# A change to a kernel

A Trainium2 kernel in raw Bass. Each change is traced through the code before it is run; then its result is given, and at the end why.

## The inputs

From the reference program:

~~~python
kernel_name = 'mk_cond_resid_d4_seqx_r2_ed1a04'
~~~

The reference program's inputs, by name, type and shape:

~~~text
x: float32 [2, 2048, 512]
itok_B_0_2: int32 [2]
condB_zX: float32 [2]
condB_zY: float32 [2]
condB_zR: float32 [2]
itok_B_0_6: int32 [2]
condB_tauraws: float32 [2]
cond_256: float32 [2, 128]
condB_bn2: float32 [2]
cond_1024: float32 [2, 512]
L0_cond_W1: float32 [512, 128]
L0_cond_b1: float32 [128]
L0_cond_v: float32 [128]
L2_cond_down_w: float32 [8, 512, 128]
L2_cond_down_b: float32 [8, 128]
L2_cond_up_w: float32 [8, 128, 512]
L2_cond_up_b: float32 [8, 512]
L2_cond_ln_g: float32 [8, 512]
L2_cond_ln_b: float32 [8, 512]
L3_cond_tau_ctx: float32 []
L3_cond_Wg: float32 [512, 1024]
L3_cond_bg: float32 [512]
L3_cond_Wn1: float32 [128, 512]
L3_cond_bn1: float32 [128]
L3_cond_Wsoma: float32 [512, 512]
L3_cond_bsoma: float32 [512]
L3_cond_Wtemp: float32 [512, 512]
L3_cond_btemp: float32 [512]
L3_cond_Wout: float32 [512, 512]
L3_cond_gamma: float32 [512]
L3_cond_beta: float32 [512]
~~~

## The kernel

This version passes the check below. Parts that the changes do not touch are left out, as marked.

~~~python
import math
from contextlib import ExitStack
import concourse.bass as bass
from concourse import mybir
F32 = mybir.dt.float32
F32R = mybir.dt.float32r
I32 = mybir.dt.int32
ALU = mybir.AluOpType
ACT = mybir.ActivationFunctionType
AX = mybir.AxisListType
P = 128
B, T, E = 2, 2048, 512
# ... lines 13 to 16 left out
GN = GT * P
NG = NT // GT
GROUPS = B * NG
LAST = GROUPS - 1
# ... lines 21 to 27 left out
def build_program(nc, x, xT, ptype, zx, zy, zr, profile, tau_raws, wn2, bn2, blend, w1, b1, v,
# ... lines 29 to 31 left out
    with ctx:
        def sb(name, shape, dt=F32, stack=ctx):
            return stack.enter_context(nc.sbuf_tensor(name, shape, dt))
        def sem(name):
            return ctx.enter_context(nc.semaphore(name))
# ... lines 37 to 66 left out
        xr = sb("xr", [P, 2, GT, E])
# ... lines 68 to 98 left out
        with s2:
            def sb2(name, shape, dt=F32):
                return sb(name, shape, dt, s2)
            x2b0 = sb2("x2b0", [P, GT, E])
# ... lines 103 to 111 left out
            wo_h = sb2("wo_h", [P, KE, E], F32R)
            wo_st, wo_l = staged("wo_l", [P, KE, E], s2)
            th = sb2("th", [P, KE, GN], F32R)
            tl = sb2("tl", [P, KE, GN], F32R)
            x2b1 = sb2("x2b1", [P, GT, E])
            xh = sb2("xh", [P, KE, GN], F32R)
            xl = sb2("xl", [P, KE, GN], F32R)
            hb1 = sb2("hb1", [P, GN])
            wn2_rep = sb2("wn2_rep", [P, 2, P])
        z = nar
        x3f = soma
        y_t = tr[:].rearrange("p i d n -> p (i d) n")
        hb = (hb0, hb1)
        junk = hb0[:]
        pairs = ((xh, xl), (th, tl))
        def x3_pair(g):
            return pairs[g % 2]
        def x2_of(q):
            return xr[:, q] if q < 2 else (x2b0, x2b1)[q % 2][:]
        def trace_pair(g):
            return pairs[(g + 1) % 2]
        def product_pair(g):
            return pairs[g % 2]
        x2T_mm = sem("x2T_mm")
        x2T_ev = sem("x2T_ev")
        row_add = sem("row_add")
        shift_add = [sem(f"shift_add{i}") for i in range(2)]
        down_mm = sem("down_mm")
        z_act = sem("z_act")
        up_mm = sem("up_mm")
        y_add = sem("y_add")
        ln_nmu = sem("ln_nmu")
        ln_ss = sem("ln_ss")
        ln_p = sem("ln_p")
        ln_rs = sem("ln_rs")
        ln_w = sem("ln_w")
        x3_done = sem("x3_done")
        x3T_mm = sem("x3T_mm")
        x3T_hi = sem("x3T_hi")
        x3T_lo = sem("x3T_lo")
        n1_mm = sem("n1_mm")
        n1_act = sem("n1_act")
        mod_mm = sem("mod_mm")
        mod_sig = sem("mod_sig")
        mod_half = sem("mod_half")
        pre_mm = sem("pre_mm")
        ctx_mm = sem("ctx_mm")
        ctx_scan = sem("ctx_scan")
        pre_add = sem("pre_add")
# ... lines 161 to 199 left out
        with s1:
# ... lines 201 to 206 left out
            xts = sb1("xts", [P, 3, KE, GN])
# ... lines 208 to 226 left out
            zin = sb1("zin", [P, B, NT])
            zout = sb1("zout", [P, B, NT])
            rnorm = sb1("rnorm", [P, B, NT])
            typ_i = sb1("typ_i", [P, B], I32)
            typ = sb1("typ", [P, B])
            sel = sb1("sel", [P, 3, B])
            coef = sb1("coef", [P, 5, B])
            cnt = sb1("cnt", [P, B, NT])
            ZX, ZY, NEG_ZR, MID = 0, 1, 3, 4
            tmask = uw[:, 1, 0:B * P].rearrange("p (b l) -> p b l", b=B)
            bmask = dw[:, 1].rearrange("p k a -> p (k a)").rearrange("p (b c d) -> p b c d", b=B, c=NT)
            early = xr[:, 1].rearrange("p g e -> p (g e)")
            hidden_m = early[:, 0:384].rearrange("p (m l) -> p m l", m=3)
            hidden_b = early[:, 384:1152].rearrange("p (m c d) -> p m c d", m=3, c=NT)
            counts = early[:, 1152:1200].rearrange("p (m c) -> p m c", m=3)
            row_bu, row_s, row_beta = ln_g_row[:, 0], ln_g_row[:, 1], gamma_row[:]
            as_slot = lambda t: t.rearrange("p (k u) l -> p k (u l)", k=KE)
            as_tiles = lambda t: t.rearrange("p k (u l) -> p (k u) l", u=1)
            xt_slot = [[xts[:, 0], xts[:, 1], xts[:, 2], as_slot(probT[:])],
# ... lines 246 to 252 stand in the diff
            G4, REP = (5, 0), (7, 0)
            TURNED = ((3, 4, 1, 2), (1, 2, 1, 2))
            POOLED = lambda b, c: (3, 4, 0, 6)[c % 4] if b else (3, 4, 7)[c % 3]
            ids_in = sem("ids_in")
            coef_in = sem("coef_in")
            rows_in = sem("rows_in")
            rows_set = sem("rows_set")
            x_in = [[sem(f"x_in{b}{j}") for j in range(NG)] for b in range(B)]
            xt_in = [[sem(f"xt_in{b}{j}") for j in range(NG)] for b in range(B)]
            beside_out = [[sem(f"beside_out{b}{j}") for j in range(NG)] for b in range(B)]
            local_out = [sem(f"local_out{q}") for q in range(GROUPS)]
            x2_in = sem("x2_in")
            before_add = sem("before_add")
            after_add = sem("after_add")
            w_in = [sem(f"w_in{i}") for i in range(3)]
            wn2_set = sem("wn2_set")
            w_hi = sem("w_hi")
            w_lo = sem("w_lo")
            pool_const = sem("pool_const")
            masks_set = sem("masks_set")
            params_set = sem("params_set")
            setup_a = sem("setup_a")
            w1_in = sem("w1_in")
            v_set = sem("v_set")
            hid_mm = sem("hid_mm")
            hid_act = sem("hid_act")
            score_mm = sem("score_mm")
            wlog_set = sem("wlog_set")
            score_use = sem("score_use")
            stat = sem("stat")
            wcol_act = sem("wcol_act")
            wsel_act = sem("wsel_act")
            zsum_mm = sem("zsum_mm")
            blog_set = sem("blog_set")
            bexp_act = sem("bexp_act")
            bx_lo = sem("bx_lo")
            prob_sub = sem("prob_sub")
# ... lines 290 to 308 left out
            with nc.Block() as block:
                def x1_of(n):
                    return xb[:, n // NG, part(n % NG)]
                def beside_rows(b, j, shift):
                    at = GN * j + 1 + shift
                    return beside_dram[b:b + 1, at:at + GN].rearrange("o (c p) e -> p (o c) e", p=P)
                def local_rows(n):
                    b, j = n // NG, n % NG
                    return local_dram[b:b + 1, GN * j:GN * j + GN].rearrange("o (c p) e -> p (o c) e", p=P)
                def beside_landed(eng, b, j):
                    if 0 <= j < NG:
                        eng.wait_ge(beside_out[b][j], 32 if j in (0, NG - 1) else 16)
                @block.sync
                def _(sp):
                    def load_xt(b, j):
                        xT_b = xT[b:b + 1].rearrange("o (k p) t -> p (o k) t", p=P)
                        sp.dma_start(xt_slot[b][j], xT_b[:, :, GN * j:GN * j + GN]).then_inc(xt_in[b][j], 16)
                    def load_x(b, j):
                        x_b = x[b:b + 1].rearrange("o (c p) e -> p (o c) e", p=P)
                        sp.dma_start(xb[:, b, part(j)], x_b[:, part(j)]).then_inc(x_in[b][j], 16)
                    def store_beside(n):
                        b, j = n // NG, n % NG
                        sp.wait_ge(beside_done, n + 1)
                        done = beside_out[b][j]
                        sp.dma_start(beside_rows(b, j, 0), x1_of(n)).then_inc(done, 16)
                        if j == 0:
                            sp.dma_start(beside_dram[b:b + 1, 0], xb[1:2, b, 0]).then_inc(done, 16)
                        elif j == NG - 1:
                            sp.dma_start(beside_dram[b:b + 1, T + 1], xb[P - 2:P - 1, b, NT - 1]).then_inc(done, 16)
                    def store_local(n):
                        sp.wait_ge(local_done, n + 1)
# ... lines 340 to 346 stand in the diff
                            sp.wait_ge(beside_done, GROUPS)
                        else:
                            sp.wait_ge(x3_done, GT * (q - 1))
                        sp.wait_ge(local_out[q], 16)
                        sp.dma_start(x2_of(q), local_rows(q)).then_inc(x2_in, 16)
                    with nc.allow_non_contiguous_dma(reason="small parameters"):
                        sp.dma_start(w1_sb[:], w1.rearrange("(k p) a -> p k a", p=P)).then_inc(w1_in, 16)
                        load_xt(0, 0)
                        sp.dma_start(b1_sb[:], col(b1)).then_inc(w1_in, 16)
                        sp.dma_start(v_sb[:], col(v)).then_inc(w1_in, 16)
                        for dst, src in ((typ_i[:], ptype), (coef[:, 0], zx), (coef[:, 1], zy),
                                         (coef[:, 2], zr)):
                            sp.dma_start(dst, row(src, P)).then_inc(coef_in, 16)
                        sp.dma_start(ids[:], profile.rearrange("(o n) -> o n", o=1)).then_inc(ids_in, 16)
                        for j in range(1, NG):
                            load_xt(0, j)
                        for j in range(NG):
                            load_x(0, j)
                        sp.wait_ge(ids_in, 16)
                        sp.wait_ge(pool_const, 8)
                        for b in range(B):
                            pid = sp.value_load(ids[0:1, b:b + 1], min_val=0, max_val=7)
                            one = bass.ds(pid, 1)
                            sp.dma_start(db_cols[:, b:b + 1], down_b[one, :].rearrange("o p -> p o"))\
                              .then_inc(cols_in, 16)
                            at = slice(2 * Q * b, 2 * Q * b + 1)
                            sp.dma_start(row_bu[at], up_b[one, :]).then_inc(rows_in, 16)
                            sp.dma_start(row_s[at], ln_b[one, :]).then_inc(rows_in, 16)
# ... lines 375 to 381 left out
                        for j in range(NG):
                            load_xt(1, j)
                        for j in range(NG):
                            load_x(1, j)
                        sp.dma_start(wn1_st[:], chunks(wn1)).then_inc(w_in[2], 16)
                    sp.wait_ge(rows_set, S_ROWS)
                    for b in range(B):
                        for i, t in enumerate((row_bu, row_s)):
                            sp.dma_start(rows_dram[b:b + 1, i], t[2 * Q * b:2 * Q * b + 1]).then_inc(rows_out, 16)
                    store_beside(0)
                    sp.wait_ge(rows_out, 16 * 2 * B)
                    sp.dma_start(gamma_row[:], row(gamma, P)).then_inc(rows2_in, 16)
                    for b in range(B):
                        pid = sp.value_load(ids[0:1, b:b + 1], min_val=0, max_val=7)
                        sp.dma_start(ln_g_row[:, b], ln_g[bass.ds(pid, 1), :].broadcast_to([P, E]))\
                          .then_inc(rows2_in, 16)
                    store_beside(1)
                    sp.wait_ge(hid_mm, 2 * NG)
                    sp.dma_start(wg_st[:, 0:KE], chunks(wg)[:, 0:KE]).then_inc(w_in[0], 16)
                    store_beside(2)
# ... lines 402 to 408 stand in the diff
                    store_beside(5)
                    store_local(5)
                    beside_landed(sp, 1, 0)
                    beside_landed(sp, 1, 1)
                    sp.dma_start(ws_st[:], chunks(wsoma)).then_inc(w2_in[0], 16)
                    store_beside(6)
                    store_local(6)
                    sp.wait_ge(pool_mm, B * NT)
                    sp.dma_start(wo_st[:], chunks(wout)).then_inc(w2_in[2], 16)
                    store_beside(7)
                    store_local(7)
                    beside_landed(sp, 1, 2)
                    beside_landed(sp, 1, 3)
                    sp.dma_start(wt_st[:], chunks(wtemp)).then_inc(w2_in[1], 16)
# ... lines 423 to 428 stand in the diff
                            load_x2(g + 3)
                        sp.wait_ge(o_done, GT * g + GT)
                        sp.dma_start(out_v[:, g:g + 1].rearrange("p u c e -> p (u c) e"), xr[:, g % 2])\
                          .then_inc(o_out, 16)
                    for c in range(GT):
                        sp.wait_ge(o_done, GT * LAST + c + 1)
                        sp.dma_start(out_v[:, LAST:LAST + 1, c].rearrange("p u e -> p (u e)"),
                                     xr[:, LAST % 2, c]).then_inc(o_out, 16)
                    sp.wait_ge(o_out, 16 * (GROUPS - 1 + GT))
                @block.gpsimd
                def _(po):
                    n = [0]
                    def step(ins):
                        n[0] += 1
                        ins.then_inc(pool_const, 1)
                    def settle():
                        po.wait_ge(pool_const, n[0])
                    diag = dict(compare_op=ALU.not_equal, fill=1.0)
                    step(po.memset(ln_g_row[:].rearrange("p b e -> p (b e)"), 0.0))
                    step(po.memset(ident[:], 0.0))
# ... lines 449 to 477 left out
                    for r in range(P // Q):
                        quad = slice(Q * r, Q * r + Q)
                        step(po.affine_select(out=rep[quad, 0:3], in_=rep[quad, 0:3], base=0, pattern=[[0, 3], [-1, NT]],
                                              channel_multiplier=1, **diag))
                    assert n[0] == POOL_N, n[0]
                    flat = lambda t: t.rearrange("p g e -> p (g e)")
                    def channels(n):
                        xg = x1_of(n)
                        po.wait_ge(x1_done, GT * (n + 1))
                        if n:
                            po.wait_ge(local_done, n)
                        po.tensor_tensor(side[:, :, 1:E - 1], xg[:, :, 0:E - 2], xg[:, :, 2:E], ALU.add)\
                          .then_inc(chan, 1)
                        po.tensor_scalar(side[:, :, 0:1], xg[:, :, 1:2], 2.0, None, ALU.mult).then_inc(chan, 1)
                        po.tensor_scalar(side[:, :, E - 1:E], xg[:, :, E - 2:E - 1], 2.0, None, ALU.mult)\
                          .then_inc(chan, 1)
                    def add_up_bias(q):
                        if q == 0:
                            po.wait_ge(rows_out, 16 * 2 * B)
                        if q < 2:
                            po.wait_ge(local_done, q + 1)
                        else:
                            po.wait_ge(x2_in, 16 * (q - 1))
                        add_row(q, 0, x2_of(q), row_add)
                    def add_before(q):
                        b, j = q // NG, q % NG
                        po.wait_ge(row_add, 16 * (q + 1))
                        beside_landed(po, b, j - 1)
                        beside_landed(po, b, j)
                        po.dma_start(x2_of(q), beside_rows(b, j, -1), accum_op=ALU.add).then_inc(before_add, 16)
                    def add_after(q):
                        b, j = q // NG, q % NG
                        po.wait_ge(before_add, 16 * (q + 1))
                        beside_landed(po, b, j + 1)
                        po.dma_start(x2_of(q), beside_rows(b, j, 1), accum_op=ALU.add).then_inc(after_add, 16)
                    def weight_low(i, hi, lo, stage):
                        po.wait_ge(w_hi, i + 1)
                        po.tensor_tensor(lo, stage, f32(hi), ALU.subtract).then_inc(w_lo, 1)
                    def weight2_low(n, hi, lo, stage):
                        po.wait_ge(w2_hi, n)
                        po.tensor_tensor(lo, stage, f32(hi), ALU.subtract).then_inc(w2_lo, 1)
                    def add_row(q, i, to, done):
                        b = q // NG
                        po.dma_start(to, rows_dram[b:b + 1, i].rearrange("(p c) e -> p c e", p=1)
                                     .broadcast_to([P, GT, E]), accum_op=ALU.add).then_inc(done, 16)
                    def add_shift(q):
                        po.wait_ge(x3T_mm, KE * q + KE)
                        add_row(q, 1, xr[:, q % 2], shift_add[q % 2])
                    def rstd(ready, ss, eps, rs, n, chain, done, c):
                        po.wait_ge(ready, n + 1)
                        po.tensor_tensor(rs[:, c:c + 1], ss[:, c:c + 1], eps, ALU.add).then_inc(chain, 1)
                        po.wait_ge(chain, n + 1)
                        po.tensor_tensor(rs[:, c:c + 1], rs[:, c:c + 1], NEG_HALF, ALU.pow).then_inc(done, 1)
                    channels(0)
                    add_up_bias(0)
                    channels(1)
                    add_before(0)
                    add_up_bias(1)
                    add_after(0)
                    channels(2)
                    weight_low(0, wn1_h[:], wn1_l[:], wn1_st[:])
                    add_before(1)
                    channels(3)
                    add_after(1)
                    weight_low(1, wg_h[:, 0:KE], wg_l[:, 0:KE], wg_st[:, 0:KE])
                    channels(4)
                    for c in range(GT):
                        rstd(ln_ss, ss_a, EPSILON, rs_a, c, ln_p, ln_rs, c)
# ... lines 546 to 567 stand in the diff
                            rstd(o_ss, ss_o, EPSILON_4, rs_o, GT * g + c, o_p, o_rs, c)
                @block.scalar
                def _(act):
                    def load(dst, src):
                        act.dma_start(dst, src).then_inc(params_in, 16)
                        n_params[0] += 16
                    with nc.allow_non_contiguous_dma(reason="small parameters"):
                        load(taus[:, 0:1], row(tau_ctx, P))
                        load(taus[:, 1:3], row(tau_raws, P))
                        load(wn2_col[:], wn2.rearrange("d p -> p d"))
                        load(bias_n2[:], row(bn2, P))
                        for d in range(2):
                            load(blend_sb[:, d], col(blend[d]))
                        load(bias_g[:], col(bg))
                        load(bias_soma[:], col(bsoma))
                        load(bias_temp[:], col(btemp))
                        load(bias_n1[:], col(bn1))
                    assert n_params[0] == N_PARAMS
                    def tanh(b, j):
                        n = NG * b + j
# ... lines 588 to 612 left out
                            act.wait_ge(prob_sub, NG * b + j + 1)
                            act.activation(prob[:, part(j)], prob[:, part(j)], ACT.Exp).then_inc(prob_act, 1)
                    def sums_raw(b):
                        act.wait_ge(g4_mm, NG * (b + 1))
                        act.activation(g_raw[:], bank[G4[b]][:], ACT.Copy).then_inc(g_cp, 1)
                    def sums_hi(b):
                        act.wait_ge(rep_mm, b + 1)
                        act.activation(g_hl[:, b], bank[REP[b]][:], ACT.Copy).then_inc(g_hi, 1)
                    def bw_evict(b, j):
                        act.wait_ge(bxT_mm, NG * b + j + 1)
                        if b > 0:
                            act.wait_ge(pool_mm, NT * (b - 1) + GT * (j + 1))
                        act.activation(bw_hl[0:64, part(j)].rearrange("k c t -> k (c t)"),
                                       bank[TURNED[b][j]][0:64], ACT.Copy).then_inc(bw_cp, 1)
                    def probT_evict(b, j):
                        act.wait_ge(probT_mm, NG * b + j + 1)
                        act.activation(probT[:, part(j)].rearrange("p c l -> p (c l)"), bank[TURNED[b][j]][:],
                                       ACT.Copy).then_inc(probT_cp, 1)
                    def mix_local(n):
                        b = n // NG
# ... lines 633 to 640 stand in the diff
                        b = n // NG
                        act.wait_ge(mix_v, n + 1)
                        act.wait_ge(chan, 3 * (n + 1))
                        act.activation(x1_of(n), x1_of(n), ACT.Identity, scale=coef[:, ZY, b:b + 1])\
                           .then_inc(beside_done, 1)
                    def x2_evict(q):
                        if q == 0:
                            beside_landed(act, 0, 1)
                        for k in ks:
                            act.wait_ge(x2T_mm, KE * q + k + 1)
                            act.activation(wide[:, k], bank[X2T(q)[k]][:], ACT.Identity,
                                           bias=up_cols[:, q // NG, k:k + 1]).then_inc(x2T_ev, 1)
                    def relu(q):
                        act.wait_ge(down_mm, q + 1)
                        act.activation(z[:], bank[DOWN(q)][:], ACT.Relu, bias=db_cols[:, q // NG:q // NG + 1])\
                           .then_inc(z_act, 1)
                    def ln_moments(q, c):
                        n = GT * q + c + 1
                        act.wait_ge(y_add, n)
                        act.activation(nmu_a[:, c:c + 1], sum_a[:, c:c + 1], ACT.Copy, scale=-1.0 / E)\
# ... lines 661 to 679 left out
                            n = 2 * g + d + 1
                            act.wait_ge(mod_mm, n)
                            act.activation(mod[:, d], bank[MOD[d]][:], ACT.Tanh, bias=bias_n2[:, d:d + 1], scale=0.5)\
                               .then_inc(mod_sig, 1)
                            act.wait_ge(mod_sig, n)
                            act.activation(mod[:, d], mod[:, d], ACT.Identity, bias=ONE, scale=0.5)\
                               .then_inc(mod_half, 1)
                    def keep_ctx(g, k):
                        act.wait_ge(ctx_scan, KE * g + k + 1)
                        act.activation(carry[:, k, 0:1], hb[k % 2][:, GN - 1:GN], ACT.Copy).then_inc(ctx_kept, 1)
                    def sigmoid_gate(g, k):
                        act.wait_ge(pre_add, KE * g + k + 1)
                        act.activation(wgb[:, k % 2], wgb[:, k % 2], ACT.Tanh, bias=bias_g[:, k:k + 1],
                                       scale=0.5)\
                           .then_inc(wg_act, 1)
                    def keep_traces(g, k):
                        act.wait_ge(tr_scan, 2 * (KE * g + k + 1))
                        act.activation(carry[:, k, 1:3], tr[:, k % 2, :, GN - 1], ACT.Copy).then_inc(carried, 1)
                    def trace_hi(g, k):
                        act.wait_ge(blended, KE * g + k + 1)
# ... lines 700 to 706 stand in the diff
                        act.wait_ge(gated, KE * g + k + 1)
                        act.activation(soma[:, k], bank[SOMA[k]][:], ACT.Gelu,
                                       bias=bias_soma[:, k:k + 1]).then_inc(soma_act, 1)
                    def gate(g, k):
                        act.wait_ge(temp_mm, KE * g + k + 1)
                        act.activation(wide[:, k], bank[TEMP[k]][:], ACT.Tanh,
                                       bias=bias_temp[:, k:k + 1], scale=0.5).then_inc(gate_act, 1)
                    def product_hi(g, k):
                        act.wait_ge(prod, KE * g + k + 1)
                        act.activation(product_pair(g)[0][:, k], wide[:, k], ACT.Copy).then_inc(prod_hi, 1)
                    def out_moments(g, c):
                        n = GT * g + c + 1
                        act.wait_ge(out_mm, n)
                        act.activation(hb1[:], bank[OUT[c]][:], ACT.Identity, accum_out=sum_o[:, c:c + 1])\
                           .then_inc(o_sum, 1)
                        act.wait_ge(o_sum, n)
                        act.activation(nmu_o[:, c:c + 1], sum_o[:, c:c + 1], ACT.Copy, scale=-1.0 / E)\
                           .then_inc(o_nmu, 1)
                        act.wait_ge(o_nmu, n)
                        act.activation(junk, bank[OUT[c]][:], ACT.Square, bias=nmu_o[:, c:c + 1],
# ... lines 727 to 793 left out
                    beside_landed(act, 0, 3)
# ... lines 795 to 801 left out
                    for g in range(GROUPS):
# ... lines 803 to 812 left out
                        if g == 0:
                            weight_hi(2, wo_h[:], wo_st[:])
# ... lines 815 to 846 left out
                def _(pe):
                    def hidden(b, j):
# ... lines 849 to 852 left out
                        elif b == 1 and j == 0:
                            pe.wait_ge(hid_act, NG)
                        elif b == 1 and j == 1:
                            pe.wait_ge(g_cp, 1)
                        elif b == 1:
# ... lines 858 to 862 left out
                    def scores(b, j):
# ... lines 864 to 867 left out
                        elif b == 1 and j < 2:
                            pe.wait_ge(probT_cp, 3 + j)
                        elif b == 1:
# ... lines 871 to 913 left out
                    def prob_transposes(b, j):
# ... lines 915 to 917 left out
                        elif j < 2:
# ... lines 919 to 925 left out
                    def pooled(b, c):
# ... lines 927 to 934 left out
                        elif n == 1:
                            pe.wait_ge(probT_cp, 2)
                        elif b == 0 and c >= 3:
                            pe.wait_ge(x1_done, n - 2)
                        elif b and c < 2:
                            pe.wait_ge(x1_done, NT)
                        elif b and c == 2:
                            pe.wait_ge(g_lo, B)
                        elif b and c == 3:
                            pe.wait_ge(norm, B)
                        elif b:
                            pe.wait_ge(x1_done, n - 3)
                        acc = bank[POOLED(b, c)][:]
                        pe.matmul(acc, probT[:, c], xb[:, b, c], start=True, stop=False)
                        pe.matmul(acc, bw_hl[:, c], g_hl[:, b], start=False, stop=True).then_inc(pool_mm, 1)
                    def split3(acc, wh, wl, xh_, xl_, start, stop):
                        pe.matmul(acc, wl, xh_, start=start, stop=False)
                        pe.matmul(acc, wh, xl_, start=False, stop=False)
                        return pe.matmul(acc, wh, xh_, start=False, stop=stop)
                    def by_x3(g, acc, w_h, w_l, off, cols):
                        xh, xl = x3_pair(g)
                        for i in ks:
                            ins = split3(acc, w_h[:, off + i, cols], w_l[:, off + i, cols], xh[:, i], xl[:, i],
                                         i == 0, i == KE - 1)
                        return ins
                    def chunk(k):
                        return slice(P * k, P * k + P)
                    def x2_transposes(q):
                        g = q - 1
                        pe.wait_ge(after_add, 16 * (q + 1))
                        if q == 0:
                            pe.wait_ge(hid_act, B * NG)
                            pe.wait_ge(x1_done, NT)
                        for k in ks:
                            if q == 0 and k >= 2:
                                pe.wait_ge(x2T_ev, k - 1)
                            if g >= 0 and k == 0:
                                pe.wait_ge(mod_sig, 2 * g + 2)
                            if g >= 0 and k == 2:
                                pe.wait_ge(pre_add, KE * g + 2)
                            if g >= 0 and k == 3:
                                pe.wait_ge(ctx_scan, KE * g + 2)
                            for c in range(GT):
                                last = pe.transpose(bank[X2T(q)[k]][:, chunk(c)], x2_of(q)[:, c, chunk(k)], ident[:])
                            last.then_inc(x2T_mm, 1)
                    def down(q):
                        b = q // NG
                        pe.wait_ge(lw_in[b], 32)
                        pe.wait_ge(x2T_ev, KE * q + 3)
                        for k in ks:
                            if k == KE - 1:
                                pe.wait_ge(x2T_ev, KE * q + KE)
# ... lines 987 to 1003 left out
                    def x3_transposes(q):
                        pe.wait_ge(x3_done, GT * q + GT)
                        for k in ks:
                            if q == 0 and k >= 2:
                                pe.wait_ge(x3T_hi, k - 1)
                            for c in range(GT):
                                last = pe.transpose(bank[X3T(q)[k]][:, chunk(c)], xr[:, q % 2, c, chunk(k)], ident[:])
                            last.then_inc(x3T_mm, 1)
                    def front(g):
# ... lines 1013 to 1022 left out
                        for k in ks:
                            if k == 0:
                                pe.wait_ge(x3T_hi, KE * g + 3)
                            elif k == 1:
                                pe.wait_ge(n1_act, g + 1)
                            elif k == 2:
# ... lines 1029 to 1034 left out
                            elif k == 1 and g > 0:
                                pe.wait_ge(o_done, GT * g)
                            elif k == 3:
# ... lines 1038 to 1048 left out
                    def soma_in(g, k, adapted):
# ... lines 1050 to 1053 left out
                        elif k == 1:
                            pe.wait_ge(ctx_scan, KE * g + 3)
                        elif k == 2 and adapted:
                            pe.wait_ge(x2T_ev, KE * (g + 1) + 1)
                        elif k == 2:
                            pe.wait_ge(mod_sig, 2 * g + 2)
                        elif adapted:
# ... lines 1061 to 1077 left out
                    def output(g):
                        ph, pl = product_pair(g)
                        for c in range(GT):
                            for i in ks:
                                if c == 0:
                                    pe.wait_ge(prod_lo, KE * g + i + 1)
                                last = split3(bank[OUT[c]][:], ph[:, i, chunk(c)], pl[:, i, chunk(c)],
                                              wo_h[:, i], wo_l[:, i], i == 0, i == KE - 1)
# ... lines 1086 to 1149 left out
                    for g in range(GROUPS):
# ... lines 1151 to 1167 left out
                def _(ve):
# ... lines 1169 to 1190 left out
                    mask(ve.tensor_tensor(coef[:, MID], coef[:, ZX], coef[:, ZY], ALU.add))
                    settle()
                    mask(ve.tensor_scalar(coef[:, MID], coef[:, MID], -2.0, 1.0, ALU.mult, ALU.add))
                    settle()
                    mask(ve.tensor_tensor(coef[:, MID], coef[:, MID], coef[:, 2], ALU.add))
# ... lines 1196 to 1198 left out
                    mask(ve.tensor_tensor(sel[:, 2], sel[:, 0], sel[:, 1], ALU.add))
                    settle()
                    mask(ve.tensor_scalar(sel[:, 2], sel[:, 2], -1.0, 1.0, ALU.mult, ALU.add))
                    settle()
                    ve.wait_ge(pool_const, POOL_N)
                    for b in range(B):
# ... lines 1205 to 1209 left out
                        for m in (1, 2):
                            for dst, src in kinds:
                                mask(ve.scalar_tensor_tensor(dst, src(m), sel[:, m, b:b + 1], dst,
                                                             ALU.mult, ALU.add))
# ... lines 1214 to 1219 left out
                    def read_scores(b, j):
# ... lines 1221 to 1228 left out
                        ve.tensor_tensor(prob[:, part(j)], acc, tmask[:, one].broadcast_to([P, GT, P]),
                                         ALU.add).then_inc(score_use, 1)
                        ve.wait_ge(score_use, k + 1)
                        link(ve.tensor_reduce(imax[:, b, part(j)], prob[:, part(j)], AX.X, ALU.max), False)
                    def softmax_in(b):
# ... lines 1234 to 1236 left out
                        link(ve.tensor_tensor(blog[:], bmask[:, b], bmax[:, one].broadcast_to([P, NT, NT]), ALU.add))
# ... lines 1238 to 1252 left out
                    def normalise_out(b):
# ... lines 1254 to 1258 left out
                        link(ve.tensor_reduce(zout[:, b], bexp[:], AX.X, ALU.add), False)
                    def normalise(b):
                        ve.wait_ge(prob_act, NG * (b + 1))
                        link(ve.tensor_reduce(zin[:, b], prob[:], AX.X, ALU.add))
                        link(ve.tensor_tensor(zin[:, b], zin[:, b], zout[:, b], ALU.add))
# ... lines 1264 to 1269 left out
                    def x1(b, c):
                        n = NT * b + c
                        ve.wait_ge(pool_mm, n + 1)
                        ve.scalar_tensor_tensor(xb[:, b, c], bank[POOLED(b, c)][:], rnorm[:, b, c:c + 1],
                                                xb[:, b, c], ALU.mult, ALU.add).then_inc(x1_done, 1)
# ... lines 1275 to 1278 left out
                    def stencil(n):
# ... lines 1280 to 1283 left out
                        ve.scalar_tensor_tensor(s, flat(side), coef[:, ZX, b:b + 1], s, ALU.mult, ALU.add)\
                          .then_inc(local_done, 1)
                    def rows():
# ... lines 1287 to 1289 left out
                        made(ve.tensor_tensor(row_s, row_s, row_beta, ALU.add))
# ... lines 1291 to 1301 left out
                    def params_alpha():
                        ve.wait_ge(setup_a, 1)
                        param(ve.tensor_scalar(alpha[:], alpha[:], 1.0, None, ALU.add))
                        param(ve.reciprocal(alpha[:], alpha[:]), False)
                    def params_blend():
                        ve.wait_ge(setup_a, 2)
                        param(ve.tensor_tensor(blend_t[:, 2], blend_w[:, 0], blend_w[:, 1], ALU.add))
# ... lines 1309 to 1316 left out
                    def y_sum(q, c):
                        ve.wait_ge(up_mm, GT * q + c + 1)
                        if q == 0 and c == 0:
                            beside_landed(ve, 0, 2)
                        ve.scalar_tensor_tensor(y_t[:, c], bank[UP(q)[c]][:], 1.0, x2_of(q)[:, c],
                                                ALU.mult, ALU.add, accum_out=sum_a[:, c:c + 1]).then_inc(y_add, 1)
                    def ln_weigh(q, c):
# ... lines 1324 to 1326 left out
                        ve.scalar_tensor_tensor(y_t[:, c], y_t[:, c], nmu_a[:, c:c + 1], ln_g_row[:, q // NG],
                                                ALU.add, ALU.mult).then_inc(ln_w, 1)
                    def ln_apply(q, c):
# ... lines 1330 to 1333 left out
                        ve.scalar_tensor_tensor(xr[:, q % 2, c], y_t[:, c], rs_a[:, c:c + 1], x2_of(q)[:, c],
                                                ALU.mult, ALU.add).then_inc(x3_done, 1)
# ... lines 1336 to 1340 left out
                    def logits(g, k):
# ... lines 1342 to 1346 left out
                        elif not first:
                            ve.wait_ge(ctx_kept, KE * (g - 1) + k + 3)
                        ve.tensor_tensor_scan(h, alpha[:, 0:1].broadcast_to([P, GN]), bank[CTX[k]][:],
                                              0.0 if first else carry[:, k, 0:1], ALU.mult, ALU.add)\
# ... lines 1351 to 1353 left out
                        ve.tensor_tensor(w, bank[PRE[k]][:], h, ALU.add).then_inc(pre_add, 1)
                    def traces(g, k):
# ... lines 1356 to 1358 left out
                        ve.scalar_tensor_tensor(w, w, 1.0, x3f[:, k], ALU.add, ALU.mult).then_inc(gated, 1)
                        ve.wait_ge(gated, KE * g + k + 1)
                        for d in range(2):
                            if k == 0:
                                ve.wait_ge(mod_half, 2 * g + d + 1)
                            ve.scalar_tensor_tensor(t[:, d], w, blend_w[:, d, k:k + 1], mod[:, d],
                                                    ALU.mult, ALU.mult).then_inc(tr_in, 1)
                        if not first:
                            ve.wait_ge(carried, KE * (g - 1) + k + 1)
                        for d in range(2):
                            ve.wait_ge(tr_in, 2 * (KE * g + k) + d + 1)
                            ve.tensor_tensor_scan(t[:, d], alpha[:, 1 + d:2 + d].broadcast_to([P, GN]), t[:, d],
                                                  0.0 if first else carry[:, k, 1 + d:2 + d], ALU.mult, ALU.add)\
                              .then_inc(tr_scan, 1)
                    def blend_traces(g, k):
                        t = tr[:, k % 2]
                        ve.wait_ge(tr_scan, 2 * (KE * g + k + 1))
                        ve.wait_ge(carried, KE * g + k + 1)
                        ve.tensor_tensor(t[:, 1], t[:, 0], t[:, 1], ALU.add).then_inc(blended, 1)
                    def trace_lo(g, k):
# ... lines 1379 to 1385 stand in the diff
                        ve.wait_ge(soma_act, KE * g + k + 1)
                        ve.wait_ge(gate_act, KE * g + k + 1)
                        ve.scalar_tensor_tensor(wide[:, k], wide[:, k], 1.0, soma[:, k], ALU.add, ALU.mult).then_inc(prod, 1)
                    def product_lo(g, k):
                        ph, pl = product_pair(g)
                        ve.wait_ge(prod_hi, KE * g + k + 1)
                        ve.tensor_tensor(pl[:, k], wide[:, k], f32(ph[:, k]), ALU.subtract).then_inc(prod_lo, 1)
                    def out_apply(g, c):
                        t = wgb[:, c % 2]
                        n = GT * g + c + 1
                        if c == 0:
                            ve.wait_ge(shift_add[g % 2], 16 * (g // 2 + 1))
                        ve.wait_ge(o_ss, n)
                        ve.scalar_tensor_tensor(t, bank[OUT[c]][:], nmu_o[:, c:c + 1], gamma_row[:],
                                                ALU.add, ALU.mult).then_inc(o_w, 1)
                        ve.wait_ge(o_w, n)
                        ve.wait_ge(o_rs, n)
                        ve.scalar_tensor_tensor(xr[:, g % 2, c], t, rs_o[:, c:c + 1], xr[:, g % 2, c],
                                                ALU.mult, ALU.add).then_inc(o_done, 1)
                    read_scores(0, 0)
# ... lines 1406 to 1479 left out
                    for g in range(GROUPS):
# ... lines 1481 to 1567 left out
~~~

## The check

Each version is built for the chip and then run in the instruction-level simulator with its race detector on. The run must end, and the outputs must be finite and agree with the reference within bounds. A version can fail by a data race, a semaphore race, a deadlock, NaN or inf, wrong values, a read of memory that it has not written, or a refusal by the build. The simulator fills memory that was never written with NaN and refuses most reads of bytes that still belong to an earlier tile.

## Change 1, to the kernel above

~~~diff
--- before.py
+++ after.py
@@ -246,7 +246,9 @@
                        [wg_raw[:, 0:KE], wg_raw[:, KE:], wg_st[:, 0:KE], wg_st[:, KE:]]]
             side = as_tiles(xts[:, 2])
             def local_of(n):
-                return xr[:, n] if n < 2 else as_tiles(xts[:, n % 2])
+                if n < 2:
+                    return xr[:, n]
+                return (as_tiles(xts[:, 0]), as_tiles(xts[:, 1]), x2b0[:])[(n - 2) % 3]
             HID = ((0, 1, 0, 1), (0, 5, 0, 5))
             SCORE = ((2, 3, 2, 3), (1, 2, 1, 2))
             COLS = 6
@@ -340,7 +342,7 @@
                         sp.dma_start(local_rows(n), local_of(n)).then_inc(local_out[n], 16)
                     def load_x2(q):
                         if q == 2:
-                            beside_landed(sp, 0, 0)
+                            sp.wait_ge(local_out[GROUPS - 1], 16)
                         elif q == 3:
                             sp.wait_ge(x1_done, B * NT)
                             sp.wait_ge(local_done, GROUPS)
@@ -402,7 +404,6 @@
                     store_local(2)
                     sp.dma_start(wg_st[:, KE:], chunks(wg)[:, KE:]).then_inc(w_in[1], 16)
                     store_beside(3)
-                    load_x2(2)
                     store_local(3)
                     store_beside(4)
                     store_local(4)
@@ -423,6 +424,7 @@
                     sp.wait_ge(blog_set, B)
                     sp.wait_ge(score_use, B * NG)
                     load_adapter(sp, 1, sp.value_load(ids[0:1, 1:2], min_val=0, max_val=7))
+                    load_x2(2)
                     out_v = out.rearrange("b (u c p) e -> p (b u) c e", p=P, c=GT)
                     for g in range(GROUPS - 1):
                         if g + 3 < GROUPS:
@@ -546,22 +548,25 @@
                     weight_low(2, wg_h[:, KE:], wg_l[:, KE:], wg_st[:, KE:])
                     channels(5)
                     add_shift(0)
-                    add_up_bias(2)
                     channels(6)
                     channels(7)
                     weight2_low(1, ws_h[:], ws_l[:], ws_st[:])
                     for g in range(GROUPS):
-                        if g + 2 < GROUPS:
+                        if g == 1:
+                            add_before(g + 1)
+                            add_after(g + 1)
+                        if g and g + 2 < GROUPS:
                             add_before(g + 2)
-                            if g == 0:
-                                weight2_low(2, wo_h[:], wo_l[:], wo_st[:])
                             add_after(g + 2)
                         if g == 0:
+                            weight2_low(2, wo_h[:], wo_l[:], wo_st[:])
                             weight2_low(3, wt_h[:], wt_l[:], wt_st[:])
                         if g < LAST:
                             for c in range(GT):
                                 rstd(ln_ss, ss_a, EPSILON, rs_a, GT * (g + 1) + c, ln_p, ln_rs, c)
                             add_shift(g + 1)
+                        if g == 0:
+                            add_up_bias(2)
                         if g + 3 < GROUPS:
                             add_up_bias(g + 3)
                         for c in range(GT):
@@ -633,8 +638,10 @@
                         act.wait_ge(x1_done, GT * (n + 1))
                         if n < 2:
                             act.wait_ge(masks_set, S_MASKS)
-                        elif n >= 4:
-                            act.wait_ge(local_out[n - 2], 16)
+                        elif n == 4:
+                            beside_landed(act, 0, 0)
+                        elif n > 4:
+                            act.wait_ge(local_out[n - 3], 16)
                         act.activation(local_of(n), x1_of(n), ACT.Identity, bias=coef[:, MID, b:b + 1],
                                        scale=coef[:, NEG_ZR, b:b + 1]).then_inc(mix_u, 1)
                     def scale_beside(n):
@@ -700,7 +707,7 @@
                         if g > 0:
                             act.wait_ge(out_mm, GT * g)
                         elif k == 0:
-                            act.wait_ge(local_out[GROUPS - 2], 16)
+                            act.wait_ge(local_out[GROUPS - 3], 16)
                         act.activation(trace_pair(g)[0][:, k], tr[:, k % 2, 1], ACT.Copy).then_inc(t_hi, 1)
                     def soma_gelu(g, k):
                         act.wait_ge(soma_mm, KE * g + k + 1)
@@ -1379,7 +1386,7 @@
                         th, tl = trace_pair(g)
                         ve.wait_ge(t_hi, KE * g + k + 1)
                         if g == 0 and k == 0:
-                            ve.wait_ge(local_out[GROUPS - 1], 16)
+                            ve.wait_ge(local_out[GROUPS - 2], 16)
                         ve.tensor_tensor(tl[:, k], tr[:, k % 2, 1], f32(th[:, k]), ALU.subtract)\
                           .then_inc(t_lo, 1)
                     def product(g, k):
~~~

### Trace

1. Hunks in order.
 - `local_of`: groups 0 and 1 stay in `xr`. Groups 2 to 7 rotate over `xts[:, 0]`, `xts[:, 1]` and `x2b0`.
 - `load_x2`: for q = 2 the wait `beside_landed(sp, 0, 0)` becomes `local_out[GROUPS - 1]`.
 - sync queue: `load_x2(2)` moves from behind `store_beside(3)` to just before the output loop.
 - gpsimd queue: `add_up_bias(2)` moves from before `channels(6)` to the end of trip g = 0. `add_before(2)` and `add_after(2)` move to g = 1. `weight2_low(2)` leaves the gap between the adds.
 - `mix_local`: n = 4 waits for `beside_out[0][0]`, n > 4 for `local_out[n - 3]`.
 - `trace_hi` and `trace_lo`: the `local_out` index drops by one in each.

2. Rotation by hand. The stores run to number 7, so GROUPS = 8, with NG = 4 and GT = 4. n = 2 uses xts0, 3 uses xts1, 4 uses x2b0, 5 uses xts0, 6 uses xts1, 7 uses x2b0. The slot is reused three groups later, and `act.wait_ge(local_out[n - 3], 16)` gives 5 on 2, 6 on 3 and 7 on 4. Each `local_out` semaphore carries one DMA, so 16 means that DMA has landed. Reuse is ordered.

3. What lies under `x2b0` when n = 4 writes it? It is the first printed tile of `s2`, and the head of `s1` is left out. The old `load_x2(2)` overwrote `x2b0` after `beside_landed(sp, 0, 0)`, which fits x1 group 0 lying below. The new ScalarE write takes the same wait, 32 for j = 0, covering both stores that read group 0. Behind `beside_done` 1 stand `mix_v` 1 and `chan` 3, so the mix, the stencil's centre term and `channels(0)` have already read it. The printed lines show no later reader.

4. Are the new operands legal? `x2b0[:]` is [P, GT, E] fp32 in SBUF, the same shape as `as_tiles(xts[:, 0])`. ScalarE, VectorE and DMA may all use SBUF.

5. Trace waits. Previously n = 6 was the last in xts0 and n = 7 the last in xts1. Now n = 5 ends xts0 and n = 6 ends xts1. `trace_hi` at `local_out[5]` and `trace_lo` at `local_out[6]` follow that shift, if `th` and `tl` lie on xts0 and xts1 as the old waits indicate. `x2b1` would then lie on `side`, and `load_x2(3)` still waits `local_done` 8.

6. Can the sync move deadlock? `load_x2(2)` waits `local_out[7]`, then `local_out[2]`, both from stores issued earlier on this queue. None of the printed commands ahead of it needs `x2_in`. On gpsimd, `channels(6)` and `channels(7)` no longer sit behind `x2_in`, so `local_done` can reach 8. Trip 0 needs q = 1 for rstd and `add_shift(1)`, whose adds were issued earlier. `add_up_bias(2)` and `add_up_bias(3)` need `load_x2(2)` and `load_x2(3)`, both ahead of sync's first `o_done` wait. The q = 2 adds come at the start of trip 1, before the rstd of q = 2. No cycle appears in the printed lines.

7. Does `load_x2(2)` overwrite data still being read? The last local use of `x2b0` is n = 7, and its store is awaited in full. That orders the load after the read.

8. The shared counter `x2_in`. `add_up_bias(2)` does `po.wait_ge(x2_in, 16 * (q - 1))`, that is 16, and `add_up_bias(3)` waits 32. On sync, `load_x2(2)` is now followed directly, at g = 0, by `load_x2(3)`. Does anything hold the second load until the first has landed? Its waits are `x1_done`, `local_done` 8, `beside_done` 8 and `local_out[3]`, and none of them depends on `x2_in`. `local_out[7]`, awaited just before, already implies `local_done` 8. Two DMAs can therefore be in flight on one semaphore.

9. Was that closed before? Formerly `add_up_bias(2)` stood before `channels(6)` and `channels(7)` on gpsimd. `load_x2(3)` needed `local_done` 8, which follows `channels(7)`, which the Pool queue issued only after its wait of 16 on `x2_in`. The second load could not start until the first had been observed. The moved line removes that chain.

10. What can meet the wait of 16? The Trainium skill's DMA page says each participating engine posts its own increment, so two DMAs sharing one semaphore can reach a threshold before the first has landed. It adds that completion is not FIFO per issuing engine. Some of `load_x2(3)`'s increments can stand in for missing ones of `load_x2(2)`, and the accumulate into `x2b0` could then begin on partly loaded rows.

11. The same question for `row_add`. `add_up_bias(2)` and `add_up_bias(3)` are now adjacent: the `if g == 0:` call, then `if g + 3 < GROUPS:` with q = 3. Between them stands only the `x2_in` wait. Then g = 1 runs `add_before(2)` with `po.wait_ge(row_add, 48)`. The count before these two DMAs is 32, and both add 16. In the old order `add_before(2)` had waited for 48 before `add_up_bias(3)` was issued. Now 48 can be met by a mixture. rstd for output group 0 comes between in time, but none of its semaphores says that the row add for q = 2 has landed. The accumulating `add_before(2)` could then overlap the row accumulate on `x2b0`, which the skill warns loses an addition.

12. Remaining counters. `before_add`: `add_after(2)` waits 48 before `add_before(3)` is issued, so it stays one at a time. `after_add`: `add_after(2)` and `add_after(3)` are now close together, with `before_add` 64 between them. PE's wait of 48 for q = 2 may face both. The earlier code also issued `add_after(3)` without an `after_add` wait on gpsimd, so this place is weaker evidence than `x2_in` and `row_add`. Later trips go back to one row add between waits: g = 1 issues `add_up_bias(4)` after `add_before(3)` waited 64.

13. Weighing. The buffer rotation, overlay waits and queue order hold up on the printed lines. What does not is the one-in-flight discipline on `x2_in` and `row_add`: the waits of 16 and 48 can each be met by increments of two DMAs. The `x2_in` case comes first in time. A data race on `x2b0` could follow from it. The main doubt is whether the detector treats DMAs of one queue as completing in order. The forecast is a semaphore race, met first at `add_up_bias(2)`.

Verdict before the run: it fails with a semaphore race (chance of passing: 24 in 100).

### Result

The version failed with a semaphore race.

~~~text
SemaphoreRace: Pool (I-427) waits for semaphore $200 x2_in >= 16, which can be met by SP (I-228) (incremented it to 16) and also by SP (I-233) (incremented it to 32): on hardware the wait may pass after either.
~~~

## Trying a fix

Steps 8 to 10 found it: Pool I-427 is `add_up_bias(2)` waiting for 16; SP I-228 and I-233 are `load_x2(2)` and `load_x2(3)`. Load 3 must follow load 2's landing. Step 11's `row_add` slip needs a wait for 48 between the bias adds.

~~~diff
--- before.py
+++ after.py
@@ -345,4 +345,5 @@
                             sp.wait_ge(local_out[GROUPS - 1], 16)
                         elif q == 3:
+                            sp.wait_ge(x2_in, 16)
                             sp.wait_ge(x1_done, B * NT)
                             sp.wait_ge(local_done, GROUPS)
@@ -568,4 +569,5 @@
                         if g == 0:
                             add_up_bias(2)
+                            po.wait_ge(row_add, 16 * 3)
                         if g + 3 < GROUPS:
                             add_up_bias(g + 3)
~~~

Load 3's increments now follow those of load 2, and the second bias add follows 48 on `row_add`. Neither new wait needs a later command of its own queue, so no cycle appears. `add_after(3)` still follows a full wait on `add_before(3)`, as in the passing kernel. The remaining risk is the overlay of `x2b0` on left-out `s1` tiles, which the first error may have hidden. That risk looks moderate to small. Chance of passing: 83 in 100.

The patched version passed the check.

The run confirms that the two waits satisfy the checker; it was not a run on a chip. The patch cures the fault: each second DMA is issued only after the first one's threshold was observed. It gives up the overlap of `load_x2(2)` with `load_x2(3)` and of the two row adds, and keeps the rotation and the moves. The patch was not run without the `row_add` wait, so no run shows that the check needs it; step 11 gives the reason for it. No other printed place shows a need for mending.

## Why change 1 failed

The rule is in the message, and the Trainium skill's DMA page agrees: two DMAs in flight on one semaphore can fill a threshold between them. A DMA's increment that a wait for another DMA does not count is safe only when ordered after that wait or after the increments that it counted. Before the change, Pool's wait ahead of `channels(6)` gave that order.

On a chip (not run) the accumulating row add could begin on `x2b0` rows still being loaded; by the DMA page, a write landing in between is lost.

The trace in hindsight. The forecast was right, by the right cause. Steps 8 to 10 decided it, and their counts recompute.

Step 13's doubt is settled for these two SP loads: the checker does not take one queue's DMAs as finishing in order. The `row_add` fault of step 11 was named by no run; the patched version closes it with a wait for 48 before `add_up_bias(3)`.

Step 12's remark on `after_add` turned out harmless to the check: the patched version passed with that counter as it was. In the printed order `add_before(3)` is issued behind `add_after(2)` and awaited in full before `add_after(3)`. Steps 3 and 5 rested on guessed overlays, of `x2b0` and of `th` and `tl`, whose deciding lines are left out; the pass does not contradict them. Step 1 puts `add_up_bias(2)` at the end of trip g = 0; in the diff `add_up_bias(3)` and the output `rstd` calls of that trip still follow it, which does not touch the forecast.

To carry over. When a DMA or its consumer is moved on a queue, check for each counter shared by several DMAs that the next one's increments are ordered after the wait for the earlier threshold, or after the increments that this wait counts; a wait that stood elsewhere on another engine may have been what kept them apart.
